# A change to a kernel

A Trainium2 kernel in raw Bass. Each change is traced through the code before it is run; then its result is given, and at the end why.

## The inputs

The reference program's inputs, by name, type and shape:

~~~text
x: float32 [16, 128, 1024]
ctx_4096: float32 [16, 128, 1024]
mask_SxS2_bk0: bool [128, 128]
L0_xattn_w_q: float32 [1024, 1024]
L0_xattn_w_k: float32 [256, 1024]
L0_xattn_w_v: float32 [256, 1024]
L0_xattn_w_out: float32 [1024, 1024]
L0_ffn_w12: float32 [2048, 1024]
L0_ffn_b12: float32 [2048]
L0_ffn_w3: float32 [1024, 1024]
L0_ffn_b3: float32 [1024]
~~~

## The kernel

This version passes the check below. Parts that the changes do not touch are left out, as marked.

~~~python
from contextlib import ExitStack
import concourse.bass as bass
from concourse import mybir
F32 = mybir.dt.float32
F16 = mybir.dt.float16
BF16 = mybir.dt.bfloat16
U32 = mybir.dt.uint32
U8 = mybir.dt.uint8
ALU = mybir.AluOpType
ACT = mybir.ActivationFunctionType
AX_X = mybir.AxisListType.X
RMAX = bass.bass_isa.ReduceOp.max
P = 128
D = 1024
KC = D // P
SEQ = 128
HEADS, GROUPS, DH = 32, 8, 32
HPG = HEADS // GROUPS
KV = GROUPS * DH
TOK = 16 * SEQ
U = 2
AB = U * SEQ
NB = TOK // AB
FB = 512
NF = TOK // FB
FT = FB // P
M = D
MC = M // P
HALF = 512
EPS = 1e-5
VW = DH + 2
EXPONENT = 0x7F800000
MASKED = -(2.0 ** 100)
XN_SCALE = 2.0 ** 8
W_SCALE = 2.0 ** 13
Q_FACTOR = 2.0 ** -13 * DH ** -0.5
KV_FACTOR = 2.0 ** -20
C_SCORE = 2.0 ** -14
C_OUT = 2.0 ** -19
C_HID = 2.0 ** -21
C_FFN = 2.0 ** -26
NDMA_STACK = 12
def xattn_ffn(nc, x, ctx_t, mask, wq_t, wk_t, wv_t, wo_t, w12_t, b12_t, w3_t, b3_row, out):
    x_blocks = x.rearrange("(b u p) d -> b p u d", b=NB, p=P)
    x1_dram = nc.dram_tensor("x1_scratch", (TOK, D), F32, kind="Internal").ap()
# ... lines 46 to 48 left out
    def at(blocks, i):
        return blocks[bass.ds(i, 1)].rearrange("o p u d -> (o p) u d")
    with ExitStack() as stack:
        def sb(name, shape, dt):
            return stack.enter_context(nc.sbuf_tensor(name, shape, dt))
        def sem(name):
            return stack.enter_context(nc.semaphore(name))
# ... lines 56 to 59 left out
        def carve(arena, at_, n, dt=F16):
            w = n * (2 if dt is F32 else 1)
            v = arena[:, at_:at_ + w]
            return (v.bitcast(dt) if dt is F32 else v), at_ + w
        o = 0
        wq, o = carve(arena_in, o, 2 * GROUPS * KC * P)
        wq = wq.rearrange("p (s m c o) -> p s m c o", s=2, m=GROUPS, c=KC)
        ctx_in, o = carve(arena_in, o, KC * AB, F32)
        wk, o = carve(arena_in, o, 2 * KC * KV)
        wk = wk.rearrange("p (s c o) -> p s c o", s=2, c=KC)
# ... lines 70 to 81 left out
        xn, o = carve(arena_work, o, 2 * KC * AB)
        xn = xn.rearrange("p (s c n) -> p s c n", s=2, c=KC)
        q_part, o = carve(arena_work, o, 2 * 2 * 4 * AB)
        q_part = q_part.rearrange("p (r s g n) -> p r s g n", r=2, s=2, g=4)
# ... lines 86 to 99 left out
        k_part = sb("k_part", [P, 2, 2, AB], F16)
# ... lines 101 to 119 left out
        NW = GROUPS + 2 + 4 + MC + 4
        NSCALE = NW - (MC - 1)
        CH_Q, CH_K, CH_V, CH_O = 0, GROUPS, GROUPS + 1, GROUPS + 2
        CH_12, CH_3 = CH_O + 4, CH_O + 4 + MC
# ... lines 124 to 153 left out
        bank = [stack.enter_context(nc.psum_tensor(f"bank{i}", [P, HALF], F32)) for i in range(8)]
        B_SCORE, B_TURN, B_AV, B_ATTN_T, B_DENSE = bank[0:2], bank[2:4], bank[4], bank[5], bank[6:8]
        B_FFN = bank[4:8]
        B_XT = bank[0:4]
# ... lines 158 to 171 left out
        s_dense, s_dhi, s_dread = sem("dense_done"), sem("dense_hi_done"), sem("dense_read")
# ... lines 173 to 181 left out
        s_scales, s_ctxstep = sem("block_scales_done"), sem("ctx_step_done")
        s_bmax, s_btop = sem("b_max_done"), sem("b_top_done")
        s_yload, s_yres, s_yresb = sem("y_loaded"), sem("y_res_loaded"), sem("y_res_with_b3")
        s_yt, s_ythi, s_yn = sem("y_turned"), sem("yn_hi_done"), sem("yn_ready")
        s_h, s_silu, s_gated, s_hhi, s_hid = sem("h_done"), sem("silu_done"), sem("gated_done"), sem("hid_hi_done"), sem("hid_ready")
        s_y, s_yread, s_out = sem("y_done"), sem("ffn_bank_read"), sem("out_stored")
        block = stack.enter_context(nc.Block())
        def dense0(t):
            return 0 if isinstance(t, int) and t == 0 else 16 * t - 4
        Q, K, V = 0, 1, 2
        ORDER_FIRST = [(Q, m) for m in range(GROUPS)] + [(K, 0), (K, 1), (V, 0), (V, 1)]
        ORDER = [(Q, 0), (Q, 1), (Q, 2), (Q, 3), (Q, 4), (Q, 5), (K, 0), (Q, 6), (Q, 7), (K, 1), (V, 0), (V, 1)]
        K_AT, V_AT = (5, 7), (9, 10)
        def number(t, kind, i):
            return (ORDER_FIRST if isinstance(t, int) and t == 0 else ORDER).index((kind, i))
        def dense_bank(t, kind, i):
            return B_DENSE[number(t, kind, i) % 2]
        STEPS = GROUPS + 4
        CTX_SCALE_AT = 1
        ROWS_AT, ROWS_AT_END = GROUPS, 6
        def alone(engine):
            engine.sem_inc(s_alone, 1)
        chunks = []
        for m in range(GROUPS):
            chunks.append((CH_Q + m, wq_t[m], m, 1, wq[:, 0, m], wq[:, 1, m]))
        chunks.append((CH_K, wk_t, 0, 2, wk[:, 0], wk[:, 1]))
        chunks.append((CH_V, wv_t, 2, 2, wv[:, 0], wv[:, 1]))
        for k in range(4):
            quarter = [wo[:, k // 2, part, :, 256 * (k % 2):256 * (k % 2) + 256] for part in range(2)]
            chunks.append((CH_O + k, wo_t[k], 2 * (k % 2), 2, quarter[0], quarter[1]))
        for m in range(MC):
            slot = (0, 2, 8 + 3, 0, 2, 8 + 6, 8 + 7, 0)[m]
            chunks.append((CH_12 + m, w12_t[m], slot, 2 if slot < 8 else 1, w12[:, m, 0], w12[:, m, 1]))
        for k in range(4):
            quarter = [w3[:, k // 2, part, :, 256 * (k % 2):256 * (k % 2) + 256] for part in range(2)]
# ... lines 217 to 224 left out
        def stage(n):
            _, _, slot, width, _, _ = chunks[n]
            if slot >= 8:
                return arena_in[:, 4096 * (slot - 8):4096 * (slot - 7)].bitcast(F32)
            if slot >= 4:
                return score[:, slot - 4, :, :].rearrange("p u n -> p (u n)")
            return wstage[:, slot * 1024:(slot + width) * 1024]
        def scale_of(n):
            return n if n <= CH_12 else CH_12 if n < CH_3 else n - (MC - 1)
        def col(n):
            return slice(scale_of(n), scale_of(n) + 1)
        W_OUT_AT = {GROUPS: CH_O + 1, GROUPS + 2: CH_O + 2, STEPS: CH_O + 3}
        W_OUT_SUM_AT = {GROUPS + 1: CH_O + 2, GROUPS + 3: CH_O + 3}
# ... lines 238 to 240 left out
        def ready(n):
            if n in W12_ON_POOL:
                return s_wpool, W12_ON_POOL.index(n) + 1
            return s_wready, sum(k not in W12_ON_POOL for k in range(n + 1))
        def split_in(t):
            if isinstance(t, int) and t == 1:
                return W_OUT_AT
            if isinstance(t, int) and t == NB - 1:
                return W12_AT
            if isinstance(t, int) and t == NB:
                return W12_AT_END
            return {}
        def rows_dst(t):
            if isinstance(t, int) and t >= NB:
                return yn[:, :, :, AB * (t - NB):AB * (t - NB) + AB]
            return xn
        @block.sync
        def _(sp):
            def load_chunk(n):
                for last in sorted(set(w_arrival[n][0])):
                    sp.wait_ge(*ready(last))
                if n == CH_12 + 2:
                    sp.wait_ge(s_dense, dense0(NB - 1) + number(NB - 1, Q, GROUPS - 1) + 1)
                if n in (CH_12 + 5, CH_12 + 6):
                    sp.wait_ge(s_dense, dense0(NB - 1) + GROUPS + 4)
                sp.dma_start(stage(n), chunks[n][1]).then_inc(s_wload[chunks[n][2]], 16)
            def load_ctx(t):
                sp.wait_ge(s_ctx, 4 * t)
                alone(sp)
                sp.dma_start(ctx_in[:, :], ctx_t[bass.ds(t, 1)].rearrange("o p n -> (o p) n")).then_inc(s_ctxload, 16)
            def stack_q(t, half):
                sp.wait_ge(s_dread, dense0(t) + number(t, Q, 4 * half + 3) + 1)
                for j in range(HPG):
                    for r, part in ((0, 0), (1, 1), (2, 0)):
                        sp.dma_start(q_stack[DH * r:DH * r + DH, 4 * half:4 * half + 4, j, :],
                                     q_part[DH * j:DH * j + DH, half, part]).then_inc(s_qst[half], 16)
            def stack_k(t):
                sp.wait_ge(s_dread, dense0(t) + number(t, K, 1) + 1)
                for g in range(4):
                    for r, part in ((0, 0), (1, 0), (2, 1)):
                        sp.dma_start(k_stack[DH * r:DH * r + DH, :, g, :],
                                     k_part[DH * g:DH * g + DH, part]).then_inc(s_kst, 16)
            def load_x(t):
                sp.wait_ge(s_xt, 4 * t)
                alone(sp)
                rows = at(x1_blocks, t - NB) if isinstance(t, int) and t >= NB else at(x_blocks, t)
                sp.dma_start(x_in, rows).then_inc(s_xload, 16)
            def store_x1(t):
                sp.wait_ge(s_dread, dense0(t + 1) if not (isinstance(t, int) and t == NB) else dense0(t) + 4)
                alone(sp)
                sp.dma_start(at(x1_blocks, t - 1), x_res).then_inc(s_x1, 16)
                if not (isinstance(t, int) and t == NB):
                    sp.wait_ge(s_x1, 16 * t)
                    alone(sp)
                    sp.dma_start(x_res, at(x_blocks, t)).then_inc(s_xres, 16)
            def iteration(t, early=(), late=(), tail=()):
# ... lines 297 to 299 left out
                for half in range(2):
                    sp.wait_ge(s_score, 16 * (t - 1) + 8 * half + 8)
                    alone(sp)
                    stack_q(t, half)
# ... lines 304 to 349 left out
            def ffn_block(f, prefetch):
                if prefetch:
                    if isinstance(f, int) and f == 0:
                        sp.wait_ge(s_xt, 4 * (NB + 2))
                        sp.wait_ge(s_x1, 16 * NB)
                    else:
                        sp.wait_ge(s_yt, 8 * f)
                        alone(sp)
                    sp.dma_start(y_in, at(x1_ffn, f + 1)).then_inc(s_yload, 16)
                if isinstance(f, int) and f == 0:
                    for n in range(CH_3 + 2, NW):
                        load_chunk(n)
                for u in range(FT):
                    sp.wait_ge(s_yread, 8 * f + 2 * u + 2)
                    alone(sp)
                    sp.dma_start(at(out_ffn, f)[:, u], y_res[:, u]).then_inc(s_out, 16)
                sp.wait_ge(s_out, 16 * FT * (f + 1))
                alone(sp)
                if prefetch:
                    sp.dma_start(y_res, at(x1_ffn, f + 1)).then_inc(s_yres, 16)
# ... lines 370 to 372 left out
            sp.dma_start(b3_all, b3_row.broadcast_to([P, D])).then_inc(s_b3, 16)
            sp.wait_ge(s_dense, dense0(NB) + 4)
            sp.dma_start(y_res, at(x1_ffn, 0)).then_inc(s_yres, 16)
            ffn_block(0, True)
# ... lines 377 to 380 left out
        def _(pool):
            def top(n):
                pool.wait_ge(s_wmax, scale_of(n) + 1)
                pool.partition_all_reduce(w_top[:, col(n)], w_max[:, col(n)], P, RMAX).then_inc(s_wtop, 1)
            def chunk_lo(n):
                _, _, _, _, hi, lo = chunks[n]
                i = W12_ON_POOL.index(n)
                src = stage(n)
                pool.wait_ge(s_whi, n + 1)
                pool.tensor_tensor(src, src, w_scale[:, col(n)].broadcast_to([P, src.shape[1]]), ALU.mult)\
                    .then_inc(s_wscaled, 1)
                pool.wait_ge(s_wscaled, i + 1)
                pool.tensor_tensor(lo, src.rearrange("p (c o) -> p c o", c=KC), hi, ALU.subtract)\
                    .then_inc(s_wpool, 1)
            def root(n, r):
                pool.wait_ge(s_var, n + 1)
                pool.tensor_tensor(rstd[:, r:r + 1], var_scaled[:, r:r + 1], minus_half[:, :], ALU.pow)\
                    .then_inc(s_rstd, 1)
            def top_ctx(t):
                pool.wait_ge(s_ctxmax, t + 1)
                alone(pool)
                pool.partition_all_reduce(ctx_top[:, :], ctx_max[:, :], P, RMAX).then_inc(s_ctxtop, 1)
            def split_ctx(t, k):
# ... lines 404 to 406 left out
                if k == 0:
                    pool.wait_ge(s_ctxscale, t + 1)
                    if not (isinstance(t, int) and t == 0):
                        pool.wait_ge(s_dense, dense0(t))
                pool.tensor_tensor(hi, ctx_in[:, cols], spread, ALU.mult).then_inc(s_ctxhi, 1)
                pool.wait_ge(s_ctxhi, 8 * t + 2 * k + 1)
# ... lines 413 to 435 left out
            pool.memset(minus_half[:, :], -0.5).then_inc(s_vinit, 1)
            pool.memset(w_max[:, col(CH_12)], 0.0).then_inc(s_w12init, 1)
            pool.wait_ge(s_vinit, 2)
            pool.memset(v_aug[:, 0, :, :, DH:DH + 1], 1.0).then_inc(s_vinit, 1)
# ... lines 440 to 460 left out
            def ffn_block(f, prefetch):
                for u in range(FT):
                    if isinstance(f, int) and f == 0:
                        top(CH_3 + u)
                    if prefetch:
                        root(2 * NB + FT * (f + 1) + u, u % 2)
                pool.wait_ge(s_yres, 16 * f + 16)
                for u in range(FT):
                    ins = pool.tensor_tensor(y_res[:, u], y_res[:, u], b3_all, ALU.add)
                ins.then_inc(s_yresb, 1)
            ffn_block(0, True)
            with pool.Fori(1, NF - 1) as f:
                ffn_block(f, True)
            ffn_block(NF - 1, False)
        @block.scalar
        def _(act):
            w12_free = {CH_12: number(NB - 1, Q, GROUPS - 1) + 1, CH_12 + 5: number(NB - 1, K, 1) + 1,
                        CH_12 + 6: GROUPS + 4}
            def high(n):
                _, _, slot, _, hi, _ = chunks[n]
                act.wait_ge(s_wload[slot], w_arrival[n][1])
                act.wait_ge(s_wscale, scale_of(n) + 1)
                if n in (CH_12 + 3, CH_12 + 6, CH_12 + 7):
                    act.wait_ge(*ready(n - 1))
                if n in w12_free:
                    act.wait_ge(s_dense, dense0(NB - 1) + w12_free[n])
                if n == CH_3:
                    act.wait_ge(s_dense, dense0(NB) + 4)
                act.activation(hi, stage(n).rearrange("p (c o) -> p c o", c=KC), ACT.Copy,
                               scale=w_scale[:, col(n)]).then_inc(s_whi, 1)
            def chunk_sum(n):
                _, _, slot, _, hi, _ = chunks[n]
                act.wait_ge(s_wload[slot], w_arrival[n][1])
                act.activation(hi.bitcast(BF16), stage(n).rearrange("p (c o) -> p c o", c=KC), ACT.Abs,
                               accum_out=w_max[:, col(n)]).then_inc(s_wmax, 1)
            def turned_hi(t):
                for q in range(4):
                    u, h = q // 2, q % 2
                    act.wait_ge(s_xt, 4 * t + q + 1)
                    if q == 0 and isinstance(t, int) and t == NB:
                        for r in range(2):
                            act.wait_ge(s_qst[r], 16 * NDMA_STACK * NB)
                    if q == 0 and not (isinstance(t, int) and t in (0, NB + 1)):
                        act.wait_ge(s_dense, dense0(t - 1) + number(t - 1, Q, GROUPS - 1) + 1)
                    act.activation(rows_dst(t)[:, 0, 4 * h:4 * h + 4, P * u:P * u + P],
                                   B_XT[q][:, :].rearrange("p (c n) -> p c n", c=4), ACT.Copy).then_inc(s_xthi, 1)
            def q_hi(t, m):
                if m % 4 == 0 and not (isinstance(t, int) and t == 0):
                    act.wait_ge(s_qst[m // 4], 16 * NDMA_STACK * t)
                act.wait_ge(s_dense, dense0(t) + number(t, Q, m) + 1)
                act.activation(q_part[:, m // 4, 0, m % 4], dense_bank(t, Q, m)[:, 0:AB], ACT.Copy,
                               scale=Q_FACTOR).then_inc(s_dhi, 1)
            def k_hi(t, b):
                if b == 0 and not (isinstance(t, int) and t == 0):
                    act.wait_ge(s_kst, 16 * NDMA_STACK * t)
                act.wait_ge(s_dense, dense0(t) + number(t, K, b) + 1)
                act.activation(k_part[:, 0, b], dense_bank(t, K, b)[:, 0:AB], ACT.Copy, scale=KV_FACTOR).then_inc(s_dhi, 1)
            def v_hi(t, u, attend):
                if u == 0 and attend:
                    act.wait_ge(s_av, 8 * t)
                act.wait_ge(s_dense, dense0(t) + GROUPS + 2 + u + 1)
                act.activation(v_aug[:, 0, u, :, 0:DH], B_DENSE[u][:, 0:KV].rearrange("p (g w) -> p g w", g=GROUPS),
                               ACT.Copy, scale=KV_FACTOR).then_inc(s_dhi, 1)
            def exps(a, m, u):
                act.wait_ge(s_neg, 8 * a + m + 1)
                for j in range(HPG):
                    s = score[:, m % 4, u, SEQ * j:SEQ * j + SEQ]
                    ins = act.activation(s, s, ACT.Exp, bias=neg_max[:, m % 4, HPG * u + j:HPG * u + j + 1],
                                         scale=c_score[:, m:m + 1])
                ins.then_inc(s_prob, 1)
            def prob_hi(a, m):
                for u in range(U):
                    if u == 0 and m >= 2:
                        act.wait_ge(s_av, 8 * a + m - 1)
                    act.wait_ge(s_pt, 16 * a + 2 * m + u + 1)
                    act.activation(prob_t[:, m % 2, 0, u], B_TURN[u][:, :], ACT.Copy).then_inc(s_pthi, 1)
            def attn_hi(t, m):
                a = t - 1
                act.wait_ge(s_ot, 8 * a + m + 1)
                if m == 0:
                    act.wait_ge(s_dense, dense0(t))
                act.activation(attn_t[:, 0, m], B_ATTN_T[:, 0:AB], ACT.Copy).then_inc(s_othi, 1)
            def iteration(t, project, attend):
                a = t - 1
                split = split_in(t)
                for s in range(STEPS):
                    if attend and 1 <= s <= GROUPS:
                        exps(a, s - 1, 0)
                    if attend and 2 <= s < GROUPS + 2:
                        prob_hi(a, s - 2)
                    if s in split:
                        high(split[s])
                    if attend and 4 <= s:
                        attn_hi(t, s - 4)
                    if project and 1 <= s <= GROUPS:
                        q_hi(t, s - 1)
                    if attend and 1 <= s <= GROUPS:
                        exps(a, s - 1, 1)
                    if project and s - 1 in K_AT:
                        k_hi(t, K_AT.index(s - 1))
                    if isinstance(t, int) and t == 1 and s in W_OUT_SUM_AT:
                        chunk_sum(W_OUT_SUM_AT[s])
                if project:
                    v_hi(t, 0, attend)
                    v_hi(t, 1, attend)
                turned_hi(t + 1)
                if STEPS in split:
                    high(split[STEPS])
            chunk_sum(0)
# ... lines 570 to 593 left out
            def y_hi(f):
                for q in range(8):
                    act.wait_ge(s_yt, 8 * (f - 1) + q + 1)
                    if q == 0:
                        act.wait_ge(s_h, 16 * f)
                    act.activation(yn[:, 0, 4 * (q % 2):4 * (q % 2) + 4, P * (q // 2):P * (q // 2) + P],
                                   B_XT[q % 4][:, :].rearrange("p (c n) -> p c n", c=4), ACT.Copy).then_inc(s_ythi, 1)
            def ffn_block(f, prefetch):
                for m in range(MC):
                    if isinstance(f, int) and f == 0 and 2 <= m < 6:
                        high(CH_3 + m - 2)
                    act.wait_ge(s_h, 16 * f + 2 * m + 1)
                    if m >= 2:
                        act.wait_ge(s_gated, 8 * f + m - 1)
                    act.activation(silu[:, m % 2], B_FFN[2 * (m % 2)][:, :], ACT.Silu, bias=b12[:, m:m + 1],
                                   scale=c_hid[:, 0:1]).then_inc(s_silu, 1)
                    act.wait_ge(s_gated, 8 * f + m + 1)
                    act.activation(hid[:, 0, m], gated[:, m % 2], ACT.Copy, scale=hid_scale[:, 0:1]).then_inc(s_hhi, 1)
                if prefetch:
                    y_hi(f + 1)
# ... lines 614 to 620 left out
        def _(pe):
            def product(dst, lhs, rhs, before=None):
                for c in range(KC):
                    if before:
                        before(c)
                    for n, (a, b) in enumerate(((0, 0), (0, 1), (1, 0))):
                        ins = pe.matmul(dst, lhs(a, c), rhs(b, c), start=(c == 0 and n == 0),
                                        stop=(c == KC - 1 and n == 2))
                return ins
            def dense(t, k, dst, lhs, rhs):
                if not (isinstance(t, int) and t == 0 and k < 2):
                    pe.wait_ge(s_dread, dense0(t) + k - 1)
                product(dst, lhs, rhs).then_inc(s_dense, 1)
            def q_proj(t, m):
                if isinstance(t, int) and t == 0:
                    pe.wait_ge(*ready(CH_Q + m))
                if m == 0:
                    pe.wait_ge(s_xn, 4 * t + 4)
                dense(t, number(t, Q, m), dense_bank(t, Q, m)[:, 0:AB], lambda s, c: wq[:, s, m, c], lambda s, c: xn[:, s, c])
            def k_proj(t, b):
                if b == 0:
                    pe.wait_ge(s_ctx, 4 * t + 4)
                    if isinstance(t, int) and t == 0:
                        pe.wait_ge(*ready(CH_K))
                dense(t, number(t, K, b), dense_bank(t, K, b)[:, 0:AB], lambda s, c: wk[:, s, c, P * b:P * b + P],
                      lambda s, c: ctx[:, s, c])
            def v_proj(t, u):
                if isinstance(t, int) and t == 0:
                    pe.wait_ge(*ready(CH_V))
                dense(t, GROUPS + 2 + u, B_DENSE[u][:, 0:KV], lambda s, c: ctx[:, s, c, P * u:P * u + P],
                      lambda s, c: wv[:, s, c])
            def scores(t, m):
                a = t - 1
                if m == 0:
                    pe.wait_ge(s_kst, 16 * NDMA_STACK * t)
                    pe.wait_ge(s_xn, 4 * t + 4)
                if m % 4 == 0:
                    pe.wait_ge(s_qst[m // 4], 16 * NDMA_STACK * t)
                for u in range(U):
                    if m >= 1:
                        pe.wait_ge(s_sread, 16 * a + 2 * m + u - 1)
                    for j in range(HPG):
                        ins = pe.matmul(B_SCORE[u][:, SEQ * j:SEQ * j + SEQ],
                                        q_stack[0:3 * DH, m, j, SEQ * u:SEQ * u + SEQ],
                                        k_stack[0:3 * DH, m // 4, m % 4, SEQ * u:SEQ * u + SEQ], start=True, stop=True)
                    ins.then_inc(s_score, 1)
            def turn_prob(a, m):
                for u in range(U):
                    pe.wait_ge(s_prob, 16 * a + 2 * m + u + 1)
                    if m >= 1:
                        pe.wait_ge(s_ptread, 16 * a + 2 * m + u - 1)
                    for j in range(HPG):
                        ins = pe.transpose(B_TURN[u][:, SEQ * j:SEQ * j + SEQ],
                                           score[:, m % 4, u, SEQ * j:SEQ * j + SEQ], ident[:, :])
                    ins.then_inc(s_pt, 1)
            def weigh(t, m):
                a = t - 1
                if m == 0:
                    pe.wait_ge(s_dread, dense0(t))
                else:
                    pe.wait_ge(s_avread, 8 * a + m)
# ... lines 682 to 689 left out
            def turn_attn(a, m):
                pe.wait_ge(s_avread, 8 * a + m + 1)
                if m >= 1:
                    pe.wait_ge(s_otread, 8 * a + m)
                for u in range(U):
                    ins = pe.transpose(B_ATTN_T[:, P * u:P * u + P], attn[:, m % 2, P * u:P * u + P], ident[:, :])
                ins.then_inc(s_ot, 1)
            def turn_x(t, attend):
                for q in range(4):
                    u, h = q // 2, q % 2
                    if h == 0:
                        pe.wait_ge(s_norm, 2 * t + u + 1)
                    if attend and q == 0:
                        pe.wait_ge(s_sread, 16 * (t - 1))
                    if attend and q == 2:
                        pe.wait_ge(s_ptread, 16 * (t - 1))
                    for c in range(4):
                        ins = pe.transpose(B_XT[q][:, P * c:P * c + P],
                                           x_in[:, u, P * (4 * h + c):P * (4 * h + c) + P], ident[:, :])
                    ins.then_inc(s_xt, 1)
            def out_proj(t, q, k):
                a = t - 1
                h, u = q // 2, q % 2
                if q == 0:
                    pe.wait_ge(s_otread, 8 * a + 8)
                if isinstance(t, int) and t == 1 and u == 0:
                    pe.wait_ge(*ready(CH_O + 2 * h + 1))
                dense(t, k, B_DENSE[q % 2][:, :], lambda s, c: attn_t[:, s, c, P * u:P * u + P],
                      lambda s, c: wo[:, h, s, c])
            def iteration(t, project, attend):
                a = t - 1
                for s in range(STEPS):
                    if not project and s < 4:
                        out_proj(t - 1, s, 12 + s)
                    if attend and s < GROUPS:
                        scores(t, s)
                    if attend and 2 <= s < GROUPS + 2:
                        turn_prob(a, s - 2)
                    if attend and 3 <= s < GROUPS + 3:
                        weigh(t, s - 3)
                    if attend and 4 <= s:
                        turn_attn(a, s - 4)
                    if project:
                        if s < GROUPS:
                            q_proj(t, s)
                        if s in K_AT:
                            k_proj(t, K_AT.index(s))
                        if s in V_AT:
                            v_proj(t, V_AT.index(s))
                turn_x(t + 1, attend)
                if not (isinstance(t, int) and t == NB - 1):
                    for q in range(4):
                        out_proj(t, q, 12 + q if project else q)
            pe.wait_ge(s_ident, 2)
            turn_x(0, False)
            pe.wait_ge(s_vinit, 3)
            for s in range(GROUPS):
                q_proj(0, s)
            for b in range(2):
                k_proj(0, b)
            for u in range(U):
                v_proj(0, u)
            turn_x(1, False)
            iteration(1, True, True)
# ... lines 754 to 756 left out
            iteration(NB, False, True)
            def turn_y(f, half):
                for q in range(4 * half, 4 * half + 4):
                    u, h = q // 2, q % 2
                    if h == 0:
                        pe.wait_ge(s_norm, 2 * NB + FT * f + u + 1)
                    if q >= 4:
                        pe.wait_ge(s_yn, 8 * (f - 1) + q - 3)
                    for c in range(4):
                        ins = pe.transpose(B_XT[q % 4][:, P * c:P * c + P],
                                           y_in[:, u, P * (4 * h + c):P * (4 * h + c) + P], ident[:, :])
                    ins.then_inc(s_yt, 1)
            def ffn_block(f, prefetch):
                start = isinstance(f, int) and f == 0
                if start:
                    pe.wait_ge(s_xn, 4 * (NB + 2))
                else:
                    pe.wait_ge(s_yn, 8 * f)
                for m in range(MC):
                    if start:
                        pe.wait_ge(*ready(CH_12 + m))
                        if m == 0:
                            pe.wait_ge(s_avread, 8 * NB)
                            pe.wait_ge(s_otread, 8 * NB)
                        elif m == 1:
                            pe.wait_ge(s_dread, dense0(NB) + 4)
                    elif m == 0:
                        pe.wait_ge(s_yread, 8 * f - 2)
                    elif m == 1:
                        pe.wait_ge(s_yread, 8 * f)
                    if m >= 2:
                        pe.wait_ge(s_gated, 8 * f + m - 1)
                    for k in range(2):
                        product(B_FFN[2 * (m % 2) + k][:, :], lambda s, c: w12[:, m, s, c, P * k:P * k + P],
                                lambda s, c: yn[:, s, c]).then_inc(s_h, 1)
                if prefetch:
                    turn_y(f + 1, 0)
                if start:
                    pe.wait_ge(*ready(NW - 1))
                pe.wait_ge(s_hid, 8 * f + MC - 1)
                for q in range(8):
                    u, h = q // 2, q % 2
                    if q >= 4:
                        pe.wait_ge(s_yread, 8 * f + q - 3)
                    def last_hidden(c):
                        if q == 0 and c == KC - 1:
                            pe.wait_ge(s_hid, 8 * f + MC)
                    product(B_FFN[q % 4][:, :], lambda s, c: hid[:, s, c, P * u:P * u + P],
                            lambda s, c: w3[:, h, s, c], last_hidden).then_inc(s_y, 1)
                    if q == 0 and prefetch:
                        turn_y(f + 1, 1)
# ... lines 808 to 812 left out
        def _(dve):
            links = [0]
            def link(ins):
                ins.then_inc(s_chain, 1)
                links[0] += 1
                dve.wait_ge(s_chain, links[0])
            def chunk_max(n):
                slot = chunks[n][2]
                dve.wait_ge(s_wload[slot], w_arrival[n][1])
                dve.tensor_reduce(w_max[:, col(n)], stage(n), AX_X, ALU.max, apply_absolute_value=True)\
                   .then_inc(s_wmax, 1)
            def chunk_scale(n):
                c = col(n)
                dve.wait_ge(s_wtop, scale_of(n) + 1)
                link(dve.tensor_scalar(w_top[:, c], w_top[:, c], 2.0 ** -100, None, ALU.max))
                link(dve.tensor_scalar(w_exp[:, c].bitcast(U32), w_top[:, c].bitcast(U32), EXPONENT, None,
                                       ALU.bitwise_and))
                link(dve.reciprocal(w_inv[:, c], w_exp[:, c]))
                dve.tensor_scalar(w_scale[:, c], w_inv[:, c], W_SCALE, None, ALU.mult).then_inc(s_wscale, 1)
            def chunk_lo(n):
                _, _, _, _, hi, lo = chunks[n]
                dve.wait_ge(s_whi, n + 1)
                dve.scalar_tensor_tensor(out=lo, in0=stage(n).rearrange("p (c o) -> p c o", c=KC),
                                         scalar=w_scale[:, col(n)], in1=hi,
                                         op0=ALU.mult, op1=ALU.subtract).then_inc(s_wready, 1)
            def row_stats(row_tile, n, r):
                for h in range(2):
                    ins = dve.bn_stats(stats[:, h, :], row_tile[:, HALF * h:HALF * h + HALF])
                ins.then_inc(s_stat, 1)
                dve.wait_ge(s_stat, 2 * n + 1)
                alone(dve)
                dve.bn_aggr(moments[:, r], stats[:, :, :].rearrange("p a b -> p (a b)")).then_inc(s_stat, 1)
                dve.wait_ge(s_stat, 2 * n + 2)
                dve.tensor_scalar(var_scaled[:, r:r + 1], moments[:, r, 1:2], EPS,
                                  XN_SCALE ** -2, ALU.add, ALU.mult).then_inc(s_var, 1)
            def normalise(row_tile, n, r):
                dve.wait_ge(s_rstd, n + 1)
                dve.tensor_scalar(row_tile, row_tile, moments[:, r, 0:1], rstd[:, r:r + 1],
                                  ALU.subtract, ALU.mult).then_inc(s_norm, 1)
            def turned_lo(t):
                for q in range(4):
                    u, h = q // 2, q % 2
                    dve.wait_ge(s_xthi, 4 * t + q + 1)
                    dst = (slice(None), slice(4 * h, 4 * h + 4), slice(P * u, P * u + P))
                    dve.tensor_tensor(rows_dst(t)[:, 1][dst], B_XT[q][:, :].rearrange("p (c n) -> p c n", c=4),
                                      rows_dst(t)[:, 0][dst], ALU.subtract).then_inc(s_xn, 1)
            def low(dst, src, factor, hi, n_hi):
                dve.wait_ge(s_dhi, n_hi)
                dve.scalar_tensor_tensor(out=dst, in0=src, scalar=factor, in1=hi, op0=ALU.mult, op1=ALU.subtract)\
                   .then_inc(s_dread, 1)
            def q_lo(t, m):
                low(q_part[:, m // 4, 1, m % 4], dense_bank(t, Q, m)[:, 0:AB], Q_FACTOR,
                    q_part[:, m // 4, 0, m % 4], 12 * t + number(t, Q, m) + 1)
            def k_lo(t, b):
                low(k_part[:, 1, b], dense_bank(t, K, b)[:, 0:AB], KV_FACTOR, k_part[:, 0, b],
                    12 * t + number(t, K, b) + 1)
            def v_lo(t, u):
                low(v_aug[:, 1, u, :, 0:DH], B_DENSE[u][:, 0:KV].rearrange("p (g w) -> p g w", g=GROUPS), KV_FACTOR,
                    v_aug[:, 0, u, :, 0:DH], 12 * t + GROUPS + 2 + u + 1)
            def row_maxima(a, m):
                for u in range(U):
                    if u == 0 and m >= 4:
                        dve.wait_ge(s_pt, 16 * a + 2 * m - 6)
                    dve.wait_ge(s_score, 16 * a + 2 * m + u + 1)
                    alone(dve)
                    for j in range(HPG):
                        ins = dve.tensor_tensor_reduce(
                            score[:, m % 4, u, SEQ * j:SEQ * j + SEQ], B_SCORE[u][:, SEQ * j:SEQ * j + SEQ],
                            mask_add[:, :], 1.0, MASKED * 2, ALU.add, ALU.max,
                            row_max[:, m % 4, HPG * u + j:HPG * u + j + 1])
                    ins.then_inc(s_sread, 1)
                dve.wait_ge(s_sread, 16 * a + 2 * m + 2)
                dve.tensor_scalar(neg_max[:, m % 4, :], row_max[:, m % 4, :], c_neg[:, m:m + 1], None, ALU.mult)\
                   .then_inc(s_neg, 1)
            def prob_lo(a, m):
                for u in range(U):
                    dve.wait_ge(s_pthi, 16 * a + 2 * m + u + 1)
                    dve.tensor_tensor(prob_t[:, m % 2, 1, u], B_TURN[u][:, :], prob_t[:, m % 2, 0, u], ALU.subtract)\
                       .then_inc(s_ptread, 1)
            def divide(a, m):
                av = B_AV[:, 0:VW * U * HPG].rearrange("p (h w) -> p h w", w=VW)
                dve.wait_ge(s_av, 8 * a + m + 1)
                dve.reciprocal(inv_sum[:, :].rearrange("p (h o) -> p h o", o=1), av[:, :, DH:DH + 1]).then_inc(s_inv, 1)
                dve.wait_ge(s_inv, 8 * a + m + 1)
                if m >= 2:
                    dve.wait_ge(s_ot, 8 * a + m - 1)
                dve.tensor_tensor(attn[:, m % 2, :].rearrange("p (h w) -> p h w", w=DH), av[:, :, 0:DH],
                                  inv_sum[:, :].rearrange("p (h o) -> p h o", o=1).broadcast_to([P, U * HPG, DH]),
                                  ALU.mult).then_inc(s_avread, 1)
            def attn_lo(a, m):
                dve.wait_ge(s_othi, 8 * a + m + 1)
                dve.tensor_tensor(attn_t[:, 1, m], B_ATTN_T[:, 0:AB], attn_t[:, 0, m], ALU.subtract).then_inc(s_otread, 1)
            def ffn_factors():
                e12 = w_exp[:, col(CH_12)]
# ... lines 907 to 919 left out
            def output_scales(t):
                dve.tensor_scalar(c_out[:, :], out_base[:, :], ctx_exp_kept[:, 0:1], None, ALU.mult)\
                   .then_inc(s_cout, 1)
                dve.wait_ge(s_cout, t)
            def residual(t, q, k):
                h, u = q // 2, q % 2
                if q == 0:
                    dve.wait_ge(s_xres, 16 * t)
                dve.wait_ge(s_dense, dense0(t) + k + 1)
                for n in range(2):
                    cols = x_res[:, u, HALF * h + 256 * n:HALF * h + 256 * n + 256]
                    ins = dve.scalar_tensor_tensor(out=cols, in0=B_DENSE[q % 2][:, 256 * n:256 * n + 256],
                                                   scalar=c_out[:, 2 * h + n:2 * h + n + 1], in1=cols,
                                                   op0=ALU.mult, op1=ALU.add)
                ins.then_inc(s_dread, 1)
            def block_scales(t):
                if isinstance(t, int) and t == NB:
                    dve.wait_ge(s_prob, 16 * (t - 1))
                else:
                    dve.wait_ge(s_dread, dense0(t))
                dve.tensor_scalar(c_score[:, :], score_base[:, :], ctx_exp[:, 0:1], None, ALU.mult)
                dve.tensor_scalar(c_neg[:, :], score_base[:, :], ctx_exp[:, 0:1], -1.0, ALU.mult, ALU.mult)
                dve.tensor_scalar(ctx_exp_kept[:, :], ctx_exp[:, :], 1.0, None, ALU.mult).then_inc(s_scales, 1)
                dve.wait_ge(s_scales, t)
            def ctx_max_of(t):
                dve.wait_ge(s_ctxload, 16 * t + 16)
                dve.tensor_reduce(ctx_max[:, :], ctx_in[:, :], AX_X, ALU.max, apply_absolute_value=True)\
                   .then_inc(s_ctxmax, 1)
            def ctx_scale_of(t):
                dve.wait_ge(s_ctxtop, t + 1)
                dve.tensor_scalar(ctx_top[:, :], ctx_top[:, :], 2.0 ** -100, None, ALU.max).then_inc(s_ctxstep, 1)
                dve.wait_ge(s_ctxstep, 3 * t + 1)
                dve.tensor_scalar(ctx_exp[:, :].bitcast(U32), ctx_top[:, :].bitcast(U32), EXPONENT, None,
                                  ALU.bitwise_and).then_inc(s_ctxstep, 1)
                dve.wait_ge(s_ctxstep, 3 * t + 2)
                dve.reciprocal(ctx_inv[:, :], ctx_exp[:, :]).then_inc(s_ctxstep, 1)
                dve.wait_ge(s_ctxstep, 3 * t + 3)
                dve.tensor_scalar(ctx_scale[:, :], ctx_inv[:, :], W_SCALE, None, ALU.mult).then_inc(s_ctxscale, 1)
            def look_at_w12(t):
                dve.wait_ge(s_wlook, 16 * (t - 1))
                dve.tensor_reduce(w12_part[:, :], wstage[:, :], AX_X, ALU.max, apply_absolute_value=True)\
                   .then_inc(s_w12max, 1)
                dve.wait_ge(s_w12max, 2 * t - 3)
                top12 = w_max[:, col(CH_12)]
                dve.tensor_tensor(top12, top12, w12_part[:, :], ALU.max).then_inc(s_w12max, 1)
            def iteration(t, project, attend):
                a = t - 1
                split = split_in(t)
                if isinstance(t, int) and t == NB - 1:
                    dve.wait_ge(s_w12max, 2 * (NB - 3))
                    dve.sem_inc(s_wmax, 1)
                if not project:
                    output_scales(t - 1)
                if attend:
                    block_scales(t)
                for s in range(STEPS):
                    if attend and s < GROUPS:
                        row_maxima(a, s)
                    if s in split and split[s] < CH_12:
                        chunk_scale(split[s])
                    if s == 0 and isinstance(t, int) and t == 1:
                        ctx_max_of(t)
                    if project and s == CTX_SCALE_AT:
                        ctx_scale_of(t)
                    if not project and s < 4:
                        residual(t - 1, s, 12 + s)
                    if attend and 2 <= s < GROUPS + 2:
                        prob_lo(a, s - 2)
                    if attend and 3 <= s < GROUPS + 3:
                        divide(a, s - 3)
                    if attend and 4 <= s:
                        attn_lo(a, s - 4)
                    if project and 1 <= s <= GROUPS:
                        q_lo(t, s - 1)
                    if project and s - 1 in K_AT:
                        k_lo(t, K_AT.index(s - 1))
                    r0 = ROWS_AT if project else ROWS_AT_END
                    if s == r0:
                        dve.wait_ge(s_xload, 16 * t + 32)
                    if s in (r0, r0 + 1):
                        row_stats(x_in[:, s - r0], 2 * t + 2 + s - r0, s - r0)
                    if s in (r0 + 1, r0 + 2):
                        normalise(x_in[:, s - r0 - 1], 2 * t + 1 + s - r0, s - r0 - 1)
                    if s in split and split[s] not in W12_ON_POOL:
                        chunk_lo(split[s])
                    if s == 5 and isinstance(t, int) and t == NB - 1:
                        chunk_scale(CH_12)
                if project:
                    v_lo(t, 0)
                    v_lo(t, 1)
# ... lines 1010 to 1071 left out
            dve.wait_ge(s_b12, 16)
            dve.tensor_reduce(bound[:, 1:2], b12[:, :], AX_X, ALU.max, apply_absolute_value=True).then_inc(s_bmax, 1)
            iteration(NB, False, True)
            def y_stats(f, u):
                if u == 0:
                    dve.wait_ge(s_yload, 16 * f)
                row_stats(y_in[:, u], 2 * NB + FT * f + u, u % 2)
            def y_norm(f, u):
                normalise(y_in[:, u], 2 * NB + FT * f + u, u % 2)
            def y_lo(f):
                for q in range(8):
                    dve.wait_ge(s_ythi, 8 * (f - 1) + q + 1)
                    dst = (slice(None), slice(4 * (q % 2), 4 * (q % 2) + 4), slice(P * (q // 2), P * (q // 2) + P))
                    dve.tensor_tensor(yn[:, 1][dst], B_XT[q % 4][:, :].rearrange("p (c n) -> p c n", c=4),
                                      yn[:, 0][dst], ALU.subtract).then_inc(s_yn, 1)
            def ffn_block(f, prefetch):
                start = isinstance(f, int) and f == 0
                for m in range(MC):
                    if start and 2 <= m < 6:
                        chunk_scale(CH_3 + m - 2)
                    dve.wait_ge(s_h, 16 * f + 2 * m + 2)
                    dve.wait_ge(s_silu, 8 * f + m + 1)
                    dve.scalar_tensor_tensor(out=gated[:, m % 2], in0=B_FFN[2 * (m % 2) + 1][:, :],
                                             scalar=b2_scaled[:, m:m + 1], in1=silu[:, m % 2], op0=ALU.add,
                                             op1=ALU.mult).then_inc(s_gated, 1)
                    dve.wait_ge(s_hhi, 8 * f + m + 1)
                    dve.scalar_tensor_tensor(out=hid[:, 1, m], in0=gated[:, m % 2], scalar=hid_scale[:, 0:1],
                                             in1=hid[:, 0, m], op0=ALU.mult, op1=ALU.subtract).then_inc(s_hid, 1)
                    if start and 2 <= m < 6:
                        chunk_lo(CH_3 + m - 2)
                    if prefetch and 2 <= m < 2 + FT:
                        y_stats(f + 1, m - 2)
                    if prefetch and 3 <= m < 3 + FT:
                        y_norm(f + 1, m - 3)
                    if start and 1 <= m < 5:
                        chunk_max(CH_3 + m - 1)
                if start:
                    dve.tensor_scalar(c_ffn[:, :], w_exp[:, scale_of(CH_3):NSCALE], bound[:, 5:6], C_FFN, ALU.mult, ALU.mult)\
                       .then_inc(s_const3, 1)
                    dve.wait_ge(s_const3, 1)
                if prefetch:
                    y_lo(f + 1)
                dve.wait_ge(s_yresb, f + 1)
                for q in range(8):
                    u, h = q // 2, q % 2
                    dve.wait_ge(s_y, 8 * f + q + 1)
                    for k in range(2):
                        cols = y_res[:, u, HALF * h + 256 * k:HALF * h + 256 * k + 256]
                        ins = dve.scalar_tensor_tensor(out=cols, in0=B_FFN[q % 4][:, 256 * k:256 * k + 256],
                                                       scalar=c_ffn[:, 2 * h + k:2 * h + k + 1], in1=cols,
                                                       op0=ALU.mult, op1=ALU.add)
                    ins.then_inc(s_yread, 1)
# ... lines 1124 to 1127 left out
_OUT = (16, 128, 1024)
def kernel(x, ctx_4096, mask_SxS2_bk0, L0_xattn_w_q, L0_xattn_w_k, L0_xattn_w_v, L0_xattn_w_out, L0_ffn_w12,
# ... lines 1130 to 1133 left out
    def cols(w, n):
        w = np.asarray(w)
        return np.ascontiguousarray(w.reshape(w.shape[0] // n, n, KC, P).transpose(0, 3, 2, 1))\
            .reshape(w.shape[0] // n, P, KC * n)
# ... lines 1138 to 1153 left out
    args = [nc.dram_tensor(name, a.shape, mybir.dt.from_np(a.dtype), kind="ExternalInput").ap()
            for name, a in arrays.items()]
    out = nc.dram_tensor("out", (TOK, D), F32, kind="ExternalOutput").ap()
# ... lines 1157 to 1160 left out
~~~

## The check

Each version is built for the chip and then run in the instruction-level simulator with its race detector on. The run must end, and the outputs must be finite and agree with the reference within bounds. A version can fail by a data race, a semaphore race, a deadlock, NaN or inf, wrong values, a read of memory that it has not written, or a refusal by the build. The simulator fills memory that was never written with NaN and refuses most reads of bytes that still belong to an earlier tile.

## Change 1, to the kernel above

~~~diff
--- before.py
+++ after.py
@@ -188,14 +188,6 @@
         block = stack.enter_context(nc.Block())
         def dense0(t):
             return 0 if isinstance(t, int) and t == 0 else 16 * t - 4
-        Q, K, V = 0, 1, 2
-        ORDER_FIRST = [(Q, m) for m in range(GROUPS)] + [(K, 0), (K, 1), (V, 0), (V, 1)]
-        ORDER = [(Q, 0), (Q, 1), (Q, 2), (Q, 3), (Q, 4), (Q, 5), (K, 0), (Q, 6), (Q, 7), (K, 1), (V, 0), (V, 1)]
-        K_AT, V_AT = (5, 7), (9, 10)
-        def number(t, kind, i):
-            return (ORDER_FIRST if isinstance(t, int) and t == 0 else ORDER).index((kind, i))
-        def dense_bank(t, kind, i):
-            return B_DENSE[number(t, kind, i) % 2]
         STEPS = GROUPS + 4
         CTX_SCALE_AT = 1
         ROWS_AT, ROWS_AT_END = GROUPS, 6
@@ -260,7 +252,7 @@
                 for last in sorted(set(w_arrival[n][0])):
                     sp.wait_ge(*ready(last))
                 if n == CH_12 + 2:
-                    sp.wait_ge(s_dense, dense0(NB - 1) + number(NB - 1, Q, GROUPS - 1) + 1)
+                    sp.wait_ge(s_dense, dense0(NB - 1) + GROUPS)
                 if n in (CH_12 + 5, CH_12 + 6):
                     sp.wait_ge(s_dense, dense0(NB - 1) + GROUPS + 4)
                 sp.dma_start(stage(n), chunks[n][1]).then_inc(s_wload[chunks[n][2]], 16)
@@ -269,13 +261,13 @@
                 alone(sp)
                 sp.dma_start(ctx_in[:, :], ctx_t[bass.ds(t, 1)].rearrange("o p n -> (o p) n")).then_inc(s_ctxload, 16)
             def stack_q(t, half):
-                sp.wait_ge(s_dread, dense0(t) + number(t, Q, 4 * half + 3) + 1)
+                sp.wait_ge(s_dread, dense0(t) + 4 * half + 4)
                 for j in range(HPG):
                     for r, part in ((0, 0), (1, 1), (2, 0)):
                         sp.dma_start(q_stack[DH * r:DH * r + DH, 4 * half:4 * half + 4, j, :],
                                      q_part[DH * j:DH * j + DH, half, part]).then_inc(s_qst[half], 16)
             def stack_k(t):
-                sp.wait_ge(s_dread, dense0(t) + number(t, K, 1) + 1)
+                sp.wait_ge(s_dread, dense0(t) + GROUPS + 2)
                 for g in range(4):
                     for r, part in ((0, 0), (1, 0), (2, 1)):
                         sp.dma_start(k_stack[DH * r:DH * r + DH, :, g, :],
@@ -474,8 +466,7 @@
             ffn_block(NF - 1, False)
         @block.scalar
         def _(act):
-            w12_free = {CH_12: number(NB - 1, Q, GROUPS - 1) + 1, CH_12 + 5: number(NB - 1, K, 1) + 1,
-                        CH_12 + 6: GROUPS + 4}
+            w12_free = {CH_12: GROUPS, CH_12 + 4: GROUPS + 1, CH_12 + 5: GROUPS + 2, CH_12 + 6: GROUPS + 4}
             def high(n):
                 _, _, slot, _, hi, _ = chunks[n]
                 act.wait_ge(s_wload[slot], w_arrival[n][1])
@@ -501,20 +492,20 @@
                         for r in range(2):
                             act.wait_ge(s_qst[r], 16 * NDMA_STACK * NB)
                     if q == 0 and not (isinstance(t, int) and t in (0, NB + 1)):
-                        act.wait_ge(s_dense, dense0(t - 1) + number(t - 1, Q, GROUPS - 1) + 1)
+                        act.wait_ge(s_dense, dense0(t - 1) + GROUPS)
                     act.activation(rows_dst(t)[:, 0, 4 * h:4 * h + 4, P * u:P * u + P],
                                    B_XT[q][:, :].rearrange("p (c n) -> p c n", c=4), ACT.Copy).then_inc(s_xthi, 1)
             def q_hi(t, m):
                 if m % 4 == 0 and not (isinstance(t, int) and t == 0):
                     act.wait_ge(s_qst[m // 4], 16 * NDMA_STACK * t)
-                act.wait_ge(s_dense, dense0(t) + number(t, Q, m) + 1)
-                act.activation(q_part[:, m // 4, 0, m % 4], dense_bank(t, Q, m)[:, 0:AB], ACT.Copy,
+                act.wait_ge(s_dense, dense0(t) + m + 1)
+                act.activation(q_part[:, m // 4, 0, m % 4], B_DENSE[m % 2][:, 0:AB], ACT.Copy,
                                scale=Q_FACTOR).then_inc(s_dhi, 1)
             def k_hi(t, b):
                 if b == 0 and not (isinstance(t, int) and t == 0):
                     act.wait_ge(s_kst, 16 * NDMA_STACK * t)
-                act.wait_ge(s_dense, dense0(t) + number(t, K, b) + 1)
-                act.activation(k_part[:, 0, b], dense_bank(t, K, b)[:, 0:AB], ACT.Copy, scale=KV_FACTOR).then_inc(s_dhi, 1)
+                act.wait_ge(s_dense, dense0(t) + GROUPS + b + 1)
+                act.activation(k_part[:, 0, b], B_DENSE[b][:, 0:AB], ACT.Copy, scale=KV_FACTOR).then_inc(s_dhi, 1)
             def v_hi(t, u, attend):
                 if u == 0 and attend:
                     act.wait_ge(s_av, 8 * t)
@@ -556,8 +547,8 @@
                         q_hi(t, s - 1)
                     if attend and 1 <= s <= GROUPS:
                         exps(a, s - 1, 1)
-                    if project and s - 1 in K_AT:
-                        k_hi(t, K_AT.index(s - 1))
+                    if project and s in (GROUPS + 1, GROUPS + 2):
+                        k_hi(t, s - GROUPS - 1)
                     if isinstance(t, int) and t == 1 and s in W_OUT_SUM_AT:
                         chunk_sum(W_OUT_SUM_AT[s])
                 if project:
@@ -636,13 +627,13 @@
                     pe.wait_ge(*ready(CH_Q + m))
                 if m == 0:
                     pe.wait_ge(s_xn, 4 * t + 4)
-                dense(t, number(t, Q, m), dense_bank(t, Q, m)[:, 0:AB], lambda s, c: wq[:, s, m, c], lambda s, c: xn[:, s, c])
+                dense(t, m, B_DENSE[m % 2][:, 0:AB], lambda s, c: wq[:, s, m, c], lambda s, c: xn[:, s, c])
             def k_proj(t, b):
                 if b == 0:
                     pe.wait_ge(s_ctx, 4 * t + 4)
                     if isinstance(t, int) and t == 0:
                         pe.wait_ge(*ready(CH_K))
-                dense(t, number(t, K, b), dense_bank(t, K, b)[:, 0:AB], lambda s, c: wk[:, s, c, P * b:P * b + P],
+                dense(t, GROUPS + b, B_DENSE[b][:, 0:AB], lambda s, c: wk[:, s, c, P * b:P * b + P],
                       lambda s, c: ctx[:, s, c])
             def v_proj(t, u):
                 if isinstance(t, int) and t == 0:
@@ -732,10 +723,10 @@
                     if project:
                         if s < GROUPS:
                             q_proj(t, s)
-                        if s in K_AT:
-                            k_proj(t, K_AT.index(s))
-                        if s in V_AT:
-                            v_proj(t, V_AT.index(s))
+                        elif s < GROUPS + 2:
+                            k_proj(t, s - GROUPS)
+                        else:
+                            v_proj(t, s - GROUPS - 2)
                 turn_x(t + 1, attend)
                 if not (isinstance(t, int) and t == NB - 1):
                     for q in range(4):
@@ -861,11 +852,10 @@
                 dve.scalar_tensor_tensor(out=dst, in0=src, scalar=factor, in1=hi, op0=ALU.mult, op1=ALU.subtract)\
                    .then_inc(s_dread, 1)
             def q_lo(t, m):
-                low(q_part[:, m // 4, 1, m % 4], dense_bank(t, Q, m)[:, 0:AB], Q_FACTOR,
-                    q_part[:, m // 4, 0, m % 4], 12 * t + number(t, Q, m) + 1)
+                low(q_part[:, m // 4, 1, m % 4], B_DENSE[m % 2][:, 0:AB], Q_FACTOR,
+                    q_part[:, m // 4, 0, m % 4], 12 * t + m + 1)
             def k_lo(t, b):
-                low(k_part[:, 1, b], dense_bank(t, K, b)[:, 0:AB], KV_FACTOR, k_part[:, 0, b],
-                    12 * t + number(t, K, b) + 1)
+                low(k_part[:, 1, b], B_DENSE[b][:, 0:AB], KV_FACTOR, k_part[:, 0, b], 12 * t + GROUPS + b + 1)
             def v_lo(t, u):
                 low(v_aug[:, 1, u, :, 0:DH], B_DENSE[u][:, 0:KV].rearrange("p (g w) -> p g w", g=GROUPS), KV_FACTOR,
                     v_aug[:, 0, u, :, 0:DH], 12 * t + GROUPS + 2 + u + 1)
@@ -991,8 +981,8 @@
                         attn_lo(a, s - 4)
                     if project and 1 <= s <= GROUPS:
                         q_lo(t, s - 1)
-                    if project and s - 1 in K_AT:
-                        k_lo(t, K_AT.index(s - 1))
+                    if project and s in (GROUPS + 1, GROUPS + 2):
+                        k_lo(t, s - GROUPS - 1)
                     r0 = ROWS_AT if project else ROWS_AT_END
                     if s == r0:
                         dve.wait_ge(s_xload, 16 * t + 32)
~~~

### Trace

1. Hunks in order.
(a) Setup: `Q, K, V`, both ORDER lists, `K_AT`, `V_AT`, `number` and `dense_bank` go.
(b) sync `load_chunk`: chunk `CH_12 + 2` waits s_dense at dense0+8, was +9.
(c) sync `stack_q`/`stack_k`: s_dread values +4/+8 (was +4/+9) and +10 (unchanged).
(d) scalar `w12_free`: CH_12 at +8 (was +9), a new entry CH_12+4 at +9, CH_12+5 at +10, CH_12+6 at +12.
(e) scalar `turned_hi`: +8, was +9. `q_hi`, `k_hi`: direct counts, B_DENSE[m % 2] and B_DENSE[b].
(f) scalar iteration: k_hi at s = 9, 10, was 6, 8.
(g) tensor `q_proj`/`k_proj`: numbers m and 8+b, same banks as (e).
(h) tensor iteration: Q at s 0..7, K at 8, 9, V at 10, 11 (K was 5, 7; V was 9, 10).
(i) vector `q_lo`, `k_lo`: s_dhi targets 12t+m+1 and 12t+9+b.
(j) vector iteration: k_lo at s = 9, 10.

2. Do the number, the bank and the issue order agree on the tensor queue? STEPS is 12. For project, s=0..7 gives numbers 0..7, s=8,9 gives 8,9, and s=10,11 gives `GROUPS + 2 + u` = 10,11. Banks run 0,1,0,1 throughout: K0 (8) in bank 0, K1 (9) in bank 1, V0 (10) in 0, V1 (11) in 1. `out_proj(t, q, 12 + q ...)` continues with q % 2. Block 0 issues Q0..Q7, K0, K1, V0, V1, the same numbering. Every dense number has parity equal to its bank.

3. Is each bank free before it is overwritten? `dense` waits `s_dread >= dense0(t) + k - 1`, so products 0..k-2 have been read by the vector engine. For K0, k=8: target +7 covers Q0..Q6, and Q6 was the last user of bank 0. For K1: +8 covers Q7, the last user of bank 1. V0: +9 covers K0. V1: +10 covers K1. Each vector read comes after `dve.wait_ge(s_dhi, n_hi)`, so the scalar read of that bank is over too. This holds provided s_dread counts in product order: q_lo at s=1..8, k_lo at 9, 10, v_lo after the loop. It does.

4. Does s_dhi count in that order? The scalar queue has q_hi(0..7) at s=1..8, k_hi at `s in (GROUPS + 1, GROUPS + 2)` with index 0, 1, then v_hi twice. For t=2: K0 is increment 24+9=33, and k_lo waits `12 * t + GROUPS + b + 1` = 33. V0 is 35, and v_lo waits 24+8+2+0+1=35. For t=NB-1=7: K1 is 84+10=94, matched. Project-less iteration NB has no low from this family. The counts match.

5. Could the first block disagree, because its scalar and vector prologues are left out? The old ORDER_FIRST numbered K at 8, 9, which is what the new formulas give for t=0. Its targets and banks do not change.

6. Cycle check inside one middle iteration. The tensor queue at s=8 runs turn_prob(6), weigh(5), turn_attn(4), K0. K0 needs q_lo(6), vector s=7, hence q_hi(6), scalar s=7. Tensor s=9: K1 needs q_lo(7), vector s=8, and q_hi(7) at scalar s=8, which needs Q7 from tensor s=7. Tensor s=10: V0 needs k_lo(0), vector s=9; k_hi(0) at scalar s=9 needs K0 from tensor s=8. Tensor s=11: V1 needs k_lo(1), vector s=10; k_hi(1) at scalar s=10 needs K1 from tensor s=9. attn_hi at scalar s=9 (m=5) needs turn_attn(5) on tensor s=9, which precedes K1 and needs divide(5), vector s=8. At scalar s=10, attn_hi(6) needs turn_attn(6), tensor s=10, before V0, needing divide(6) and attn_lo(5), both vector s=9. Every edge goes to an equal or earlier stage with the producer placed first, so no cycle is found among the three engines.

7. Are the xn and ctx buffers held long enough? `turned_hi(t+1)` overwrites xn and waits dense0(t)+8, which is Q7 complete. Matmuls complete in program order per the Trainium skill's TensorE page, so Q0..Q6 are done too. For t=NB the destination is yn; xn (4096) and q_part (2·2·4·256 = 4096) add up to yn's 8192, and the q_part part is guarded by both s_qst waits. The ctx tile is rewritten by gpsimd only after `s_dense >= dense0(t)`, past V1 of the block before. K0 now reads ctx later, still behind `s_ctx 4 * t + 4`.

8. q_part and k_part. stack_q(t,1) waits +8: q_lo(7) is increment 8 now, so all of half 1 is written. stack_q(t,0) waits +4: q_lo(3). stack_k waits +10: k_lo(1). The next k_hi(0) waits `s_kst` at 192·t, all copies of the previous block. The k_stack write has to follow the scores of block t-1; the stack_k call is in left-out lines, but its position is not altered.

9. Does the late K1 turn the sync queue into a cycle? stack_k(t) now holds that queue until vector s=10, where before the count +10 was reached at vector s=8. The vector engine at s=8 waits `s_xload, 16 * t + 32`, meaning load_x(t+1). If load_x(t+1) stood behind stack_k(t), the new order would close a cycle. load_x(t+1) itself waits only `s_xt, 4 * (t + 1)`, met before iteration t begins, so it can stand early; three lines before the half loop (297 to 299) and those after it are left out. The same holds for the CH_O+2 load read by `chunk_sum` at scalar s=9. No printed line shows either behind stack_k.

10. Arena reuse in block NB-1=7. arena_in: wq is 2·8·8·128 = 16384 elements, ctx_in 4096 (16384..20480), wk 4096 (20480..24576). The definition of w12 is left out, but with 4096 elements a chunk in order, w12[0..3] lie on wq, w12[4] on ctx_in, w12[5] on wk. CH_12 waits +8: all of Q done, wq dead. Stage slot 11 of CH_12+2 is 12288..16384, inside wq, and +8 suffices there too. w12[4] needs ctx_in dead: the old +9 on CH_12 already passed K0 (old count 7), hence all s_ctx splits. The new +8 does not pass K0; the new entry `CH_12 + 4: GROUPS + 1` waits for K0 complete. Slots 14, 15 and CH_12+6 wait +12.

11. Can those waits close a cycle in scalar order? high(CH_12) at +8 needs Q7, from tensor s=7, which needs q_hi(5) at scalar s=6: legal from scalar s=7. CH_12+4 at +9 needs q_hi(6): legal from s=8. CH_12+5 needs its load, held at +12, thus V1, thus k_hi(1) at scalar s=10: legal from s=11, where the old order allowed s=10. W12_AT is left out, so its position cannot be read. Five chunks precede CH_12+5, and the first is legal only from about s=7, so s=11 or later fits a spacing of one chunk a step.

12. Are the removed names still used? In the printed code every use of number, dense_bank, K_AT, V_AT and ORDER has been rewritten: load_chunk, stack_q/k, w12_free, turned_hi, q/k hi and lo, q_proj/k_proj, and the three iterations. Operands keep their shapes, memories and engines.

13. Weighing: numbering, banks, counters and buffer lifetimes all agree with the new order. The riskiest access is the scalar write of w12[4] over ctx_in, and `CH_12 + 4: GROUPS + 1` waits for K0 before it. What remains is a possible queue cycle through the unseen sync order or W12_AT, for which no printed line gives evidence. The forecast is a pass, with deadlock as the main alternative.

Verdict before the run: it passes the check (chance of passing: 84 in 100).

### Result

The version passed the check.

## Why change 1 passed

A near version failed with a data race:

~~~text
PsumBankConflict: PSUM bank conflict (core 0): DVE READ(bank7) and the earlier PE WRITE(bank7) both use PSUM bank 7, partitions 0-31, and nothing orders them: the earlier instruction is PE instruction #696 and engine DVE is only synchronized with PE instructions through #686.
Prior Instruction I-2651 :  PE Matmult out=[dt.float32@bank7_set:[[512, 128], [1, 256]]] in=[dt.float16@arena_work_set+8960:[[32768, 128], [1, 256]], dt.float16@arena_in_set+6528:[[32768, 128], [1, 128]]] start_tensor_calc=False stop_tensor_calc=False tile_size=(128, 128) tile_position=(0, 0) 
[cut]
~~~

From that version to this one (the hunks that bear on the fault; 8 others are left out):

~~~diff
--- before.py
+++ after.py
@@ -189,12 +189,4 @@
         def dense0(t):
             return 0 if isinstance(t, int) and t == 0 else 16 * t - 4
-        Q, K, V = 0, 1, 2
-        ORDER_FIRST = [(Q, m) for m in range(GROUPS)] + [(K, 0), (K, 1), (V, 0), (V, 1)]
-        ORDER = [(Q, 0), (Q, 1), (Q, 2), (Q, 3), (Q, 4), (K, 0), (Q, 5), (Q, 6), (K, 1), (Q, 7), (V, 0), (V, 1)]
-        K_AT, V_AT = (5, 7), (9,10)
-        def number(t, kind, i):
-            return (ORDER_FIRST if isinstance(t, int) and t == 0 else ORDER).index((kind, i))
-        def dense_bank(t, kind, i):
-            return B_DENSE[number(t, kind, i) % 2]
         STEPS = GROUPS + 4
         CTX_SCALE_AT = 1
@@ -547,6 +538,4 @@
                     if attend and 1 <= s <= GROUPS:
                         exps(a, s - 1, 0)
-                    if project and 1 <= s <= GROUPS:
-                        q_hi(t, s - 1)
                     if attend and 2 <= s < GROUPS + 2:
                         prob_hi(a, s - 2)
@@ -555,8 +544,10 @@
                     if attend and 4 <= s:
                         attn_hi(t, s - 4)
+                    if project and 1 <= s <= GROUPS:
+                        q_hi(t, s - 1)
                     if attend and 1 <= s <= GROUPS:
                         exps(a, s - 1, 1)
-                    if project and s - 1 in K_AT:
-                        k_hi(t, K_AT.index(s - 1))
+                    if project and s in (GROUPS + 1, GROUPS + 2):
+                        k_hi(t, s - GROUPS - 1)
                     if isinstance(t, int) and t == 1 and s in W_OUT_SUM_AT:
                         chunk_sum(W_OUT_SUM_AT[s])
@@ -724,6 +715,4 @@
                     if attend and s < GROUPS:
                         scores(t, s)
-                    if project and s in K_AT:
-                        k_proj(t, K_AT.index(s))
                     if attend and 2 <= s < GROUPS + 2:
                         turn_prob(a, s - 2)
@@ -735,6 +724,8 @@
                         if s < GROUPS:
                             q_proj(t, s)
-                        if s in V_AT:
-                            v_proj(t, V_AT.index(s))
+                        elif s < GROUPS + 2:
+                            k_proj(t, s - GROUPS)
+                        else:
+                            v_proj(t, s - GROUPS - 2)
                 turn_x(t + 1, attend)
                 if not (isinstance(t, int) and t == NB - 1):
@@ -862,9 +853,8 @@
                    .then_inc(s_dread, 1)
             def q_lo(t, m):
-                low(q_part[:, m // 4, 1, m % 4], dense_bank(t, Q, m)[:, 0:AB], Q_FACTOR,
-                    q_part[:, m // 4, 0, m % 4], 12 * t + number(t, Q, m) + 1)
+                low(q_part[:, m // 4, 1, m % 4], B_DENSE[m % 2][:, 0:AB], Q_FACTOR,
+                    q_part[:, m // 4, 0, m % 4], 12 * t + m + 1)
             def k_lo(t, b):
-                low(k_part[:, 1, b], dense_bank(t, K, b)[:, 0:AB], KV_FACTOR, k_part[:, 0, b],
-                    12 * t + number(t, K, b) + 1)
+                low(k_part[:, 1, b], B_DENSE[b][:, 0:AB], KV_FACTOR, k_part[:, 0, b], 12 * t + GROUPS + b + 1)
             def v_lo(t, u):
                 low(v_aug[:, 1, u, :, 0:DH], B_DENSE[u][:, 0:KV].rearrange("p (g w) -> p g w", g=GROUPS), KV_FACTOR,
@@ -976,6 +966,4 @@
                     if attend and s < GROUPS:
                         row_maxima(a, s)
-                    if project and 1 <= s <= GROUPS:
-                        q_lo(t, s - 1)
                     if s in split and split[s] < CH_12:
                         chunk_scale(split[s])
@@ -992,6 +980,8 @@
                     if attend and 4 <= s:
                         attn_lo(a, s - 4)
-                    if project and s - 1 in K_AT:
-                        k_lo(t, K_AT.index(s - 1))
+                    if project and 1 <= s <= GROUPS:
+                        q_lo(t, s - 1)
+                    if project and s in (GROUPS + 1, GROUPS + 2):
+                        k_lo(t, s - GROUPS - 1)
                     r0 = ROWS_AT if project else ROWS_AT_END
                     if s == r0:
~~~

`dense` lets product k write once `pe.wait_ge(s_dread, dense0(t) + k - 1)` holds. That is a bare count, so it frees the right bank only if the vector engine reads products in the order in which the tensor engine issues them. This rule comes from the code.

Here both orders are Q0..Q7, K0, K1, V0, V1. The vector loop runs `q_lo(t, s - 1)` at s 1..8 and `k_lo(t, s - GROUPS - 1)` at 9 and 10, then `v_lo`.

The near version issued K0 (number 5, bank 7) before Q5 (number 6). At s=6, however, its vector queue ran `q_lo(5)` first and `k_lo(0)` at the end. Q6 (number 7, bank 7) waits for +6, and `q_lo(5)` supplies the sixth increment, so K0 is still unread. K1 and Q7 are swapped in the same way.

The message fits. The printed PE write to bank 7 reads arena_in offset 6528 = 6·1024 + 3·128, which is `wq` for m=6, c=3: Q6. The DVE read of bank 7 is not printed as an instruction; likely it is `k_lo(0)`. The Trainium skill's PSUM page makes a TensorE write against a VectorE read of one bank and quadrant a hardware error, and the overwrite also endangers K0's low part. Neither version has been run on a chip.

The trace in hindsight. The forecast was right. Step 3 decided it: "This holds provided s_dread counts in product order", closed by q_lo at s=1..8, k_lo at 9 and 10, then v_lo. That is exactly what the near version lacked. Step 4 made the same check for s_dhi. 

Steps 8, 9, 10 and 11 leaned on left-out lines: the place of `stack_k` and `load_x` in the sync queue, the layout of `w12`, and `W12_AT`. The result settles the open doubt of steps 9 and 11 for the simulator: no queue cycle arose. It also shows no race in the block NB-1 arena reuse that step 10 examined.

To carry over. When products that share banks are reordered and a bare count frees each bank, compare the producer's issue order with the reader's order within every step, since a count does not say which bank was read.
